# Expert output biases applied right after the first expert pair, with the hand-over from the expert phase to attention reordered and its waits narrowed

A Trainium2 kernel in raw Bass, reviewed for correctness before it was run.

## The reference

~~~python
import numpy as np
import jax
import jax.numpy as jnp
def _softmax(x, axis=-1):
    return jax.nn.softmax(x, axis=axis)
def _gelu(x):
    return jax.nn.gelu(x, approximate=True)
def _silu(x):
    return jax.nn.silu(x)
def _sigmoid(x):
    return jax.nn.sigmoid(x)
def _layernorm(x, axis=-1, eps=1e-05):
    m = jnp.mean(x, axis=axis, keepdims=True)
    v = jnp.var(x, axis=axis, keepdims=True)
    return (x - m) / jnp.sqrt(v + eps)
def _scatter_add(tgt, idx, src, axis=0):
    return tgt.at[idx].add(src)
def _segment_sum(src, seg, n):
    return jax.ops.segment_sum(src, seg, n)
kernel_name = 'mk_prb_d1_jaxref_r8_3fcf5b'
def setup_inputs(seed: int=0):
    np.random.seed(seed)
    _w = jnp.asarray
    def _L0_attn_setup():
        import math
        import jax, jax.numpy as jnp
        import numpy as np
        NUM_HEADS = 32
        NUM_KV_HEADS = 8
        HEAD_DIM = 128
        HIDDEN = 512
        ROPE_THETA = 500000.0
        ROPE_FACTOR = 8.0
        HIGH_FF = 4.0
        LOW_FF = 1.0
        ORIG_MAX_POS = 1024
        def _llama3_inv_freq():
            inv = 1.0 / ROPE_THETA ** (np.arange(0, HEAD_DIM, 2, dtype=np.float32) / HEAD_DIM)
            wavelen = 2.0 * np.pi / inv
            low_wl = ORIG_MAX_POS / LOW_FF
            high_wl = ORIG_MAX_POS / HIGH_FF
            inv_scaled = np.where(wavelen > low_wl, inv / ROPE_FACTOR, inv)
            smooth = (ORIG_MAX_POS / wavelen - LOW_FF) / (HIGH_FF - LOW_FF)
            smoothed = (1.0 - smooth) / ROPE_FACTOR * inv + smooth * inv
            is_medium = (wavelen <= low_wl) & (wavelen >= high_wl)
            return jnp.asarray(np.where(is_medium, smoothed, inv_scaled), dtype=jnp.float32)
        def _rotate_half(x):
            h = x.shape[-1] // 2
            return jnp.concatenate([-x[..., h:], x[..., :h]], axis=-1)
        key = jax.random.key(seed)
        ks = jax.random.split(key, 5)
        s = 0.02
        return {'x': jax.random.normal(ks[0], (1, 256, HIDDEN), dtype=jnp.float32), 'Wq': jax.random.normal(ks[1], (NUM_HEADS * HEAD_DIM, HIDDEN), dtype=jnp.float32) * s, 'Wk': jax.random.normal(ks[2], (NUM_KV_HEADS * HEAD_DIM, HIDDEN), dtype=jnp.float32) * s, 'Wv': jax.random.normal(ks[3], (NUM_KV_HEADS * HEAD_DIM, HIDDEN), dtype=jnp.float32) * s, 'Wo': jax.random.normal(ks[4], (HIDDEN, NUM_HEADS * HEAD_DIM), dtype=jnp.float32) * s}
    _L0_attn_in = _L0_attn_setup()
    def _L0_ffn_setup():
        import jax, jax.numpy as jnp
        import numpy as np
        DIM = 512
        INTER = 128
        E = 16
        GROUPS = 4
        LIM = 2
        K = 2
        SHARED_INTER = 2 * INTER
        SCALE = 1.0
        key = jax.random.key(seed)
        ks = jax.random.split(key, 16)
        def n(k, shape, s=0.02):
            return jax.random.normal(k, shape, jnp.float32) * s
        return {'x': jax.random.normal(ks[0], (1, 256, DIM), jnp.float32), 'router_w': n(ks[1], (DIM, E)), 'router_b': n(ks[2], (E,)), 'router_bias': n(ks[3], (E,), 1.0), 'ew1': n(ks[4], (E, DIM, INTER)), 'eb1': n(ks[5], (E, INTER)), 'ew2': n(ks[6], (E, DIM, INTER)), 'eb2': n(ks[7], (E, INTER)), 'ew3': n(ks[8], (E, INTER, DIM)), 'eb3': n(ks[9], (E, DIM)), 'sw1': n(ks[10], (DIM, SHARED_INTER)), 'sb1': n(ks[11], (SHARED_INTER,)), 'sw2': n(ks[12], (DIM, SHARED_INTER)), 'sb2': n(ks[13], (SHARED_INTER,)), 'sw3': n(ks[14], (SHARED_INTER, DIM)), 'sb3': n(ks[15], (DIM,))}
    _L0_ffn_in = _L0_ffn_setup()
    _d = {'L0_attn_x': _L0_attn_in['x'], 'L0_attn_Wq': _L0_attn_in['Wq'], 'L0_attn_Wk': _L0_attn_in['Wk'], 'L0_attn_Wv': _L0_attn_in['Wv'], 'L0_attn_Wo': _L0_attn_in['Wo'], 'L0_ffn_router_w': _L0_ffn_in['router_w'], 'L0_ffn_router_b': _L0_ffn_in['router_b'], 'L0_ffn_router_bias': _L0_ffn_in['router_bias'], 'L0_ffn_ew1': _L0_ffn_in['ew1'], 'L0_ffn_eb1': _L0_ffn_in['eb1'], 'L0_ffn_ew2': _L0_ffn_in['ew2'], 'L0_ffn_eb2': _L0_ffn_in['eb2'], 'L0_ffn_ew3': _L0_ffn_in['ew3'], 'L0_ffn_eb3': _L0_ffn_in['eb3'], 'L0_ffn_sw1': _L0_ffn_in['sw1'], 'L0_ffn_sb1': _L0_ffn_in['sb1'], 'L0_ffn_sw2': _L0_ffn_in['sw2'], 'L0_ffn_sb2': _L0_ffn_in['sb2'], 'L0_ffn_sw3': _L0_ffn_in['sw3'], 'L0_ffn_sb3': _L0_ffn_in['sb3']}
    _x0 = _d['L0_attn_x']
    _d['L0_attn_x'] = jax.random.normal(jax.random.fold_in(jax.random.key(seed), 1), (2, 512, 512), dtype=_x0.dtype)
    del _x0
    return _d
def reference(L0_attn_x, L0_attn_Wq, L0_attn_Wk, L0_attn_Wv, L0_attn_Wo, L0_ffn_router_w, L0_ffn_router_b, L0_ffn_router_bias, L0_ffn_ew1, L0_ffn_eb1, L0_ffn_ew2, L0_ffn_eb2, L0_ffn_ew3, L0_ffn_eb3, L0_ffn_sw1, L0_ffn_sb1, L0_ffn_sw2, L0_ffn_sb2, L0_ffn_sw3, L0_ffn_sb3):
    def _L0_attn_ref(x, Wq, Wk, Wv, Wo):
        import math
        import jax, jax.numpy as jnp
        import numpy as np
        NUM_HEADS = 32
        NUM_KV_HEADS = 8
        HEAD_DIM = 128
        HIDDEN = 512
        ROPE_THETA = 500000.0
        ROPE_FACTOR = 8.0
        HIGH_FF = 4.0
        LOW_FF = 1.0
        ORIG_MAX_POS = 1024
        def _llama3_inv_freq():
            inv = 1.0 / ROPE_THETA ** (np.arange(0, HEAD_DIM, 2, dtype=np.float32) / HEAD_DIM)
            wavelen = 2.0 * np.pi / inv
            low_wl = ORIG_MAX_POS / LOW_FF
            high_wl = ORIG_MAX_POS / HIGH_FF
            inv_scaled = np.where(wavelen > low_wl, inv / ROPE_FACTOR, inv)
            smooth = (ORIG_MAX_POS / wavelen - LOW_FF) / (HIGH_FF - LOW_FF)
            smoothed = (1.0 - smooth) / ROPE_FACTOR * inv + smooth * inv
            is_medium = (wavelen <= low_wl) & (wavelen >= high_wl)
            return jnp.asarray(np.where(is_medium, smoothed, inv_scaled), dtype=jnp.float32)
        def _rotate_half(x):
            h = x.shape[-1] // 2
            return jnp.concatenate([-x[..., h:], x[..., :h]], axis=-1)
        B, T, _ = x.shape
        G = NUM_HEADS // NUM_KV_HEADS
        q = jnp.einsum('bth,oh->bto', x, Wq).reshape(B, T, NUM_HEADS, HEAD_DIM).transpose(0, 2, 1, 3)
        k = jnp.einsum('bth,oh->bto', x, Wk).reshape(B, T, NUM_KV_HEADS, HEAD_DIM).transpose(0, 2, 1, 3)
        v = jnp.einsum('bth,oh->bto', x, Wv).reshape(B, T, NUM_KV_HEADS, HEAD_DIM).transpose(0, 2, 1, 3)
        inv_freq = _llama3_inv_freq()
        pos = jnp.arange(T, dtype=jnp.float32)
        freqs = pos[:, None] * inv_freq[None, :]
        emb = jnp.concatenate([freqs, freqs], axis=-1)
        cos, sin = (jnp.cos(emb), jnp.sin(emb))
        q = q * cos + _rotate_half(q) * sin
        k = k * cos + _rotate_half(k) * sin
        qg = q.reshape(B, NUM_KV_HEADS, G, T, HEAD_DIM)
        scale = 1.0 / math.sqrt(HEAD_DIM)
        scores = jnp.einsum('bkgtd,bksd->bkgts', qg, k) * scale
        causal = jnp.tril(jnp.ones((T, T), dtype=bool))
        scores = jnp.where(causal, scores, -jnp.inf)
        attn = jax.nn.softmax(scores, axis=-1)
        out = jnp.einsum('bkgts,bksd->bkgtd', attn, v)
        out = out.reshape(B, NUM_HEADS, T, HEAD_DIM).transpose(0, 2, 1, 3).reshape(B, T, NUM_HEADS * HEAD_DIM)
        return jnp.einsum('bto,ho->bth', out, Wo)
    def _L0_ffn_ref(x, router_w, router_b, router_bias, ew1, eb1, ew2, eb2, ew3, eb3, sw1, sb1, sw2, sb2, sw3, sb3):
        import jax, jax.numpy as jnp
        import numpy as np
        DIM = 512
        INTER = 128
        E = 16
        GROUPS = 4
        LIM = 2
        K = 2
        SHARED_INTER = 2 * INTER
        SCALE = 1.0
        shape = x.shape
        xt = x.reshape(-1, DIM)
        T = xt.shape[0]
        logits = xt @ router_w + router_b
        scores = jax.nn.softmax(logits.astype(jnp.float32), axis=-1) + router_bias
        g = scores.reshape(T, GROUPS, E // GROUPS)
        _, gidx = jax.lax.top_k(g.max(axis=-1), LIM)
        keep = jnp.zeros((T, GROUPS), bool).at[jnp.arange(T)[:, None], gidx].set(True)
        masked = jnp.where(keep[:, :, None], g, -jnp.inf).reshape(T, E)
        _, idx = jax.lax.top_k(masked, K)
        vals = (jnp.take_along_axis(scores, idx, axis=1) * SCALE).astype(x.dtype)
        gate = jnp.zeros((T, E), x.dtype).at[jnp.arange(T)[:, None], idx].add(vals)
        def step(y, p):
            w1, b1, w2, b2, w3, b3, ge = p
            h = jax.nn.silu(xt @ w1 + b1) * (xt @ w2 + b2)
            return (y + ge[:, None] * (h @ w3 + b3), None)
        y, _ = jax.lax.scan(step, jnp.zeros_like(xt), (ew1, eb1, ew2, eb2, ew3, eb3, gate.T))
        z = jax.nn.silu(xt @ sw1 + sb1) * (xt @ sw2 + sb2) @ sw3 + sb3
        return (y + z).reshape(shape)
    x = L0_attn_x
    xn = _layernorm(x, axis=-1)
    x = x + _L0_attn_ref(xn, L0_attn_Wq, L0_attn_Wk, L0_attn_Wv, L0_attn_Wo) + _L0_ffn_ref(xn, L0_ffn_router_w, L0_ffn_router_b, L0_ffn_router_bias, L0_ffn_ew1, L0_ffn_eb1, L0_ffn_ew2, L0_ffn_eb2, L0_ffn_ew3, L0_ffn_eb3, L0_ffn_sw1, L0_ffn_sb1, L0_ffn_sw2, L0_ffn_sb2, L0_ffn_sw3, L0_ffn_sb3)
    return x
_drawn_inputs = setup_inputs
def setup_inputs(seed=0):
    import zlib
    import numpy as np
    out = dict(_drawn_inputs(seed))
    spreads = {}
    factors = {'L0_attn_Wq': 4.271,
     'L0_attn_Wk': 4.181,
     'L0_ffn_router_w': 8.0,
     'L0_ffn_router_b': 184.084,
     'L0_ffn_eb1': 8.0,
     'L0_ffn_eb2': 8.0,
     'L0_ffn_sb1': 36.075,
     'L0_ffn_sb2': 34.934,
     'L0_ffn_sb3': 2.862}
    for name, (base, spread) in spreads.items():
        noise = np.random.default_rng([zlib.crc32(name.encode()), seed]).standard_normal(out[name].shape)
        drawn = base * np.exp(spread * noise) if base else spread * noise
        out[name] = jnp.asarray(drawn.astype(out[name].dtype))
    for name, factor in factors.items():
        out[name] = (out[name] * factor).astype(out[name].dtype)
    return out
~~~

## The kernel before

This version passed the check below.

Parts that the change does not touch are left out, as marked.

~~~python
from contextlib import ExitStack
import numpy as np
import concourse.bass as bass
from concourse import mybir
F32 = mybir.dt.float32
F32R = mybir.dt.float32r
BF16 = mybir.dt.bfloat16
ALU = mybir.AluOpType
ACT = mybir.ActivationFunctionType
AX_X = mybir.AxisListType.X
P = 128
B, T, D = 2, 512, 512
TB = T // P
NB = B * TB
HC = D // P
HEADS, KV = 32, 8
G = HEADS // KV
E, GROUPS, TOPG, TOPK = 16, 4, 2, 2
EG = E // GROUPS
SLOTS = E + 2
PAIRS = SLOTS // 2
EPS = 1e-5
BIG = 3.0e38
MASKED = -1.0e38
TR_BANKS, ROUTE_BANK, GATE_BANKS = (5, 6), 7, (4, 5)
LT_BANKS = (3, 4)
UP_BANKS, LIN_BANKS, DOWN_BANKS = (0, 1), (2, 3), (4, 5, 6, 7)
B3_BANKS = UP_BANKS + LIN_BANKS
S_BANKS, PROJ_BANK, OUT_BANK, PT_BANKS, OT_BANK = (0, 1, 2), 3, 4, (5, 6), 7
FIRST_Q_BANKS, FIRST_KV_BANKS, FIRST_KT_BANK = (3, 0, 1, 2), (4, 5), 6
SHARE = [((0, 1), (2, 3)), ((0, 1), (2, 3)), ((0,), (1,), (2,), (3,)), ((0,), (1,), (2,), (3,))]
HALVES = [((0,), (1,)), ((0,), (1,)), ((0, 1), (2, 3)), ((0, 1), (2, 3))]
USES = 12
USE0 = [0, 2, 4, 8]
TRS = 10
TR0 = [0, 1, 3, 6]
Q_SLOT, Q_ORDER = (4, 0, 1, 3), (1, 2, 4, 6)
K_SLOT, K_ORDER, V_SLOT, V_ORDER = 2, 3, 4, 5
def wait_count(eng, sem, value):
    if not isinstance(value, int) or value > 0:
        eng.wait_ge(sem, value)
def count(per_step, g, b, k):
    return (2 * per_step) * g + (per_step * b + k)
def block_before(g, b, i, n=1):
    i -= n
    return (g, b, i) if i >= 0 else (g, 0, i + TB) if b else (g - 1, 1, i + TB)
def build(nc, x, wq, wk, wv, wo, experts, eb3, router_w, router_b, router_bias,
          q_cos, q_sin, k_rot, out):
    gate_rows = nc.dram_tensor("gate_rows", (E, B * T), F32).ap()
    xt = x.rearrange("(n p) d -> n p d", p=P)
    ot = out.rearrange("(n p) d -> n p d", p=P)
    with ExitStack() as ctx:
        def sb(name, shape, dt=F32, stack=ctx):
            return stack.enter_context(nc.sbuf_tensor(name, shape, dt))
        def sem(name):
            return ctx.enter_context(nc.semaphore(name))
# ... lines 57 to 62 left out
        bank = [ctx.enter_context(nc.psum_tensor(f"bank{i}", [P, 512], F32)) for i in range(8)]
# ... lines 64 to 144 left out
        q_psum, q_turned, q_summed, q_hi_ok, q_split = (sem(n) for n in ("q_psum", "q_turned", "q_summed", "q_hi_ok", "q_split"))
        kv_psum, k_turned, k_summed, v_hi_ok, v_split = (sem(n) for n in ("kv_psum", "k_turned", "k_summed", "v_hi_ok", "v_split"))
        kT_psum, kT_hi_ok, kT_split = sem("kT_psum"), sem("kT_hi_ok"), sem("kT_split")
        s_psum, max_ok, exps_ok, rsum_ok, prob_ok = (sem(n) for n in ("s_psum", "max_ok", "exps_ok", "rsum_ok", "prob_ok"))
        pT_psum, pT_hi_ok, pT_split, pv_done = (sem(n) for n in ("pT_psum", "pT_hi_ok", "pT_split", "pv_done"))
        oT_hi_ok, oT_split, o_psum, o_added = (sem(n) for n in ("oT_hi_ok", "oT_split", "o_psum", "o_added"))
        stored = sem("stored")
        pool_free = sem("pool_free")
        block = ctx.enter_context(nc.Block())
        EXPERTS_DONE = NB
        @block.sync
        def _(sp):
            def load(slot, src):
                sp.dma_start(raw[:, slot, :], src).then_inc(raw_in[slot], 16)
            for n in range(NB):
                sp.dma_start(y[:, n, :], xt[n]).then_inc(x_in[n], 16)
            sp.dma_start(rw[:, :, :], router_w.rearrange("(c p) e -> p c e", p=P)).then_inc(small_in, 16)
            sp.dma_start(rb[:, 0, :], router_b.partition_broadcast(P)).then_inc(small_in, 16)
            sp.dma_start(rb[:, 1, :], router_bias.partition_broadcast(P)).then_inc(small_in, 16)
            sp.wait_ge(b3_zero, 1)
            sp.dma_start(b3[0:E + 1, :], eb3).then_inc(small_in, 16)
            for s in range(2):
                sp.dma_start(eraw[:, s, :], experts[s]).then_inc(eraw_in[s], 16)
            sp.wait_ge(gT_copied, 1)
            sp.dma_start(gate_rows, gT[0:E, :]).then_inc(gate_stored, 16)
            sp.wait_ge(gate_stored, 16)
            for h in range(G):
                load(Q_SLOT[h], wq[h])
            load(K_SLOT, wk[0])
            with sp.Fori(1, PAIRS) as q:
                for s in range(2):
                    sp.wait_ge(ew_split, 6 * q + (s - 1))
                    sp.dma_start(eraw[:, s, :], experts[bass.ds(2 * q + s, 1), :, :].rearrange("a p n -> (a p) n"))\
                      .then_inc(eraw_in[s], 16)
                for s in range(2):
                    sp.wait_ge(lin_ok, 4 * q + (s - 1))
                    sp.dma_start(gate[:, s, :], gate_rows[bass.ds(2 * q + (s - 2), 1), :].partition_broadcast(P)
                                 .rearrange("p a t -> p (a t)")).then_inc(gate_in[s], 16)
            sp.wait_ge(w_split, 1)
            load(V_SLOT, wv[0])
            sp.wait_ge(b3_added, EXPERTS_DONE)
            sp.dma_start(qc[:, :], q_cos).then_inc(tables_in, 16)
            sp.dma_start(qs[:, :], q_sin).then_inc(tables_in, 16)
            sp.dma_start(kr[:, :, :, :], k_rot).then_inc(tables_in, 16)
            def key_head(g, more):
                def row(t, n):
                    return t[bass.ds(n, 1), :, :].rearrange("a p n -> (a p) n")
                for c, order in enumerate((Q_ORDER[1], Q_ORDER[2], K_ORDER, Q_ORDER[3])):
                    sp.wait_ge(w_split, 6 * g + order)
                    load(c, row(wo, G * g + c))
                if more:
                    sp.wait_ge(w_split, 6 * g + V_ORDER)
                    load(Q_SLOT[0], row(wq, G * g + G))
                    sp.wait_ge(wo_split, 4 * g + 1)
                    load(Q_SLOT[1], row(wq, G * g + (G + 1)))
# ... lines 200 to 203 left out
                    load(Q_SLOT[3], row(wq, G * g + (G + 3)))
                    sp.wait_ge(w_split, 6 * g + (6 + Q_ORDER[0]))
                    load(V_SLOT, row(wv, g + 1))
            with sp.Fori(0, KV - 1) as g:
# ... lines 208 to 214 left out
        def _(pool):
# ... lines 216 to 228 left out
            def split(hi, lo, src, hi_ok, lo_ok, n):
                nc.gpsimd.tensor_scalar(hi, src, 1.0, 1.0, ALU.mult, ALU.mult).then_inc(hi_ok, 1)
                pool.wait_ge(hi_ok, n)
                nc.gpsimd.tensor_tensor(lo, src, hi.bitcast(F32), ALU.subtract).then_inc(lo_ok, 1)
            def expert_weights(q):
                for s in range(2):
                    pool.wait_ge(eraw_in[s], 16 * q + 16)
                    wait_count(pool, up_psum, 4 * q + (s - 1))
                    wait_count(pool, silu_ok, 4 * q + (s - 1))
                    wait_count(pool, lin_ok, 4 * q + (s - 1))
                    pool.sem_inc(pool_free, 1)
                    nc.gpsimd.tensor_copy(ebias[:, s, :], eraw[:, s, 3 * D:3 * D + 2])
# ... lines 241 to 243 left out
                for s in range(2):
                    wait_count(pool, down_psum, 8 * q)
                    pool.sem_inc(pool_free, 1)
                    split(ew_hi[:, s, 2, :], ew_lo[:, s, 2, :], eraw[:, s, 2 * D:3 * D],
# ... lines 248 to 251 left out
            def add_q(g, b, h):
                pool.wait_ge(q_turned, count(4, g, b, h + 1))
                wait_count(pool, q_split, count(4, g, b, h))
                nc.gpsimd.tensor_tensor(rot[:, 2, :], rot[:, 0, :], rot[:, 1, :], ALU.add).then_inc(q_summed, 1)
            def add_k(g, b, i):
                pool.wait_ge(k_turned, count(2, g, b, i + 1))
                nc.gpsimd.tensor_tensor(ksum[:, 2 * i:2 * i + 2, :], krot[:, 0], krot[:, 1], ALU.add)\
                    .then_inc(k_summed, 1)
            def split_q(g, h, used):
                wait_count(pool, q_psum, used)
                pool.wait_ge(raw_in[Q_SLOT[h]], 32 * g + 16)
                pool.sem_inc(pool_free, 1)
                split(wq_hi[:, h, :], wq_lo[:, h, :], raw[:, Q_SLOT[h], :], w_hi_ok, w_split, 6 * g + Q_ORDER[h])
            def split_kv(g, kv, used):
                slot, order = ((K_SLOT, K_ORDER), (V_SLOT, V_ORDER))[kv]
                wait_count(pool, kv_psum, used)
                pool.wait_ge(raw_in[slot], 32 * g + (16, 32)[kv])
                pool.sem_inc(pool_free, 1)
                src = raw[:, slot, :].rearrange("p (c o) -> p c o", c=HC)
                split(wkv_hi[:, :, kv, :], wkv_lo[:, :, kv, :], src, w_hi_ok, w_split, 6 * g + order)
            def normalise(g, b, i):
                pool.wait_ge(rsum_ok, count(4, g, b, i + 1))
                pool.sem_inc(pool_free, 1)
                for h in range(G):
                    row = prob[:, i % 2, h, 0:P * (i + 1)]
                    last = nc.gpsimd.tensor_scalar(row, row, rsum[:, G * i + h:G * i + h + 1], 1.0, ALU.mult, ALU.mult)
                last.then_inc(prob_ok, 1)
            split_q(0, 0, 0)
            split_q(0, 1, 0)
            split_kv(0, 0, 0)
            split_q(0, 2, 0)
            split_kv(0, 1, 0)
            split_q(0, 3, 0)
            add_k(0, 0, 0)
            add_q(0, 0, 0)
            add_k(0, 0, 1)
            add_q(0, 0, 1)
            add_q(0, 0, 2)
            add_q(0, 0, 3)
            def step(g, b, more):
                ng, nb = (g, 1) if b == 0 else (g + 1, 0)
                feeds = more or b == 0
                for i in range(TB):
                    if feeds and i:
                        add_q(ng, nb, i - 1)
                    normalise(g, b, i)
                    if feeds and i < 2:
                        add_k(ng, nb, i)
                    if feeds and i == TB - 1:
                        add_q(ng, nb, i)
                    if more:
                        if (b, i) == (0, 1):
                            split_q(g + 1, 0, count(4, g, 1, 1))
                        if (b, i) == (0, 2):
                            split_q(g + 1, 1, count(4, g, 1, 2))
                            split_kv(g + 1, 0, count(2, g, 1, 2))
                        if (b, i) == (0, 3):
                            split_q(g + 1, 2, count(4, g, 1, 3))
                            split_kv(g + 1, 1, count(2, g, 1, 2))
                        if (b, i) == (1, 0):
                            split_q(g + 1, 3, count(4, g, 1, 4))
            with pool.Fori(0, KV - 1) as g:
                step(g, 0, True)
                step(g, 1, True)
            step(KV - 1, 0, False)
            step(KV - 1, 1, False)
        @block.scalar
        def _(act):
            act.wait_ge(var_ready, 1)
            nc.scalar.activation(lnt[:, 1, :], lnt[:, 0, :], ACT.Sqrt).then_inc(std_ready, 1)
            for n in range(B * HC):
                c, b = n % HC, n // HC
                act.wait_ge(xT_psum, n + 1)
                nc.scalar.activation(xT_hi[:, c, b * T:(b + 1) * T], bank[TR_BANKS[n % 2]][:, :], ACT.Copy)\
                    .then_inc(xT_hi_ok, 1)
            act.wait_ge(lT_psum, 1)
            for j in range(B):
                last = nc.scalar.activation(lT[:, j * T:(j + 1) * T], bank[LT_BANKS[j]][0:E, :], ACT.Copy)
            last.then_inc(lT_copied, 1)
            act.wait_ge(shifted_ok, 1)
            nc.scalar.activation(score, score, ACT.Exp).then_inc(exp_ok, 1)
            def gates_in_rows():
                act.wait_ge(gT_psum, 1)
                for j in range(2):
                    last = nc.scalar.activation(gT[:, j * T:(j + 1) * T], bank[GATE_BANKS[j]][:, :], ACT.Copy)
                last.then_inc(gT_copied, 1)
            def pair(q):
                for t in range(4):
                    s, b = t % 2, t // 2
                    act.wait_ge(up_psum, 4 * q + (t + 1))
                    wait_count(act, h_ok, 4 * q + (t - 1))
                    nc.scalar.activation(act_out[:, t % 2, :], bank[UP_BANKS[t % 2]][:, :], ACT.Silu,
                                         bias=ebias[:, s, 0:1]).then_inc(silu_ok, 1)
                    act.wait_ge(h_ok, 4 * q + (t + 1))
                    nc.scalar.activation(h_hi[:, s, b, :], hid[:, t % 2, :], ACT.Copy).then_inc(h_hi_ok, 1)
            pair(0)
            gates_in_rows()
            with act.Fori(1, PAIRS) as q:
                pair(q)
            act.wait_ge(b3_added, EXPERTS_DONE)
            def hi_q(g, b, h):
                act.wait_ge(q_summed, count(4, g, b, h + 1))
                nc.scalar.activation(q_hi[:, b, h, :], rot[:, 2, :], ACT.Copy).then_inc(q_hi_ok, 1)
            def hi_v(g, b, i, at=PROJ_BANK):
                act.wait_ge(k_turned, count(2, g, b, i + 1))
                if i == 0:
                    wait_count(act, pv_done, count(TRS, g, b, TR0[TB - 1] + 2 - 2 * TRS))
                src = bank[at].rearrange("p (n k o) -> p n k o", n=2, k=2)[:, :, 1, :]
                nc.scalar.activation(v_hi[:, b, 2 * i:2 * i + 2, :], src, ACT.Copy).then_inc(v_hi_ok, 1)
            def hi_kT(g, b, at=PROJ_BANK):
                act.wait_ge(kT_psum, count(1, g, b, 1))
                nc.scalar.activation(kT_hi[:, b, :], bank[at][:, :], ACT.Copy).then_inc(kT_hi_ok, 1)
            def exps(g, b, i, m):
                use = USE0[i] + m
                act.wait_ge(max_ok, count(USES, g, b, use + 1))
                for k, h in enumerate(SHARE[i][m]):
                    col = slice(G * i + h, G * i + h + 1)
# ... lines 369 to 372 left out
            def hi_oT(pg, pb, pi):
                act.wait_ge(pv_done, count(TRS, pg, pb, TR0[pi] + pi + 1))
                wait_count(act, o_psum, count(4 * G, pg, pb, G * (pi - 1)))
                nc.scalar.activation(oT_hi[:, pi % 2], bank[OT_BANK].rearrange("p (h t) -> p h t", h=G), ACT.Copy)\
                    .then_inc(oT_hi_ok, 1)
            def hi_pT(g, b, n):
                act.wait_ge(pT_psum, count(TRS, g, b, n + 1))
                wait_count(act, pv_done, count(TRS, g, b, n - 1))
                nc.scalar.activation(pT_hi[:, n % 2, :], bank[PT_BANKS[n % 2]][:, :], ACT.Copy).then_inc(pT_hi_ok, 1)
            hi_v(0, 0, 0, FIRST_KV_BANKS[0])
            hi_q(0, 0, 0)
            hi_v(0, 0, 1, FIRST_KV_BANKS[1])
            hi_q(0, 0, 1)
            hi_kT(0, 0, FIRST_KT_BANK)
            hi_q(0, 0, 2)
            hi_q(0, 0, 3)
            def hi_wo(g, c):
                if not isinstance(g, int) or g > 0:
                    act.wait_ge(o_psum, 32 * g + (c - 3))
                act.wait_ge(raw_in[c], 32 * g + 32)
                nc.scalar.activation(wo_hi[:, c, :], raw[:, c, :], ACT.Copy).then_inc(wo_hi_ok, 1)
            def slot(g, b, i, more, begun):
                following = (g, 1) if b == 0 else (g + 1, 0)
                feeds = more or b == 0
                last = block_before(g, b, i)
                values = [last[:2] + (TR0[last[2]] + j,) for j in range(last[2] + 1)] if begun else []
# ... lines 399 to 449 left out
        def _(dve):
            done = [0]
            def link(ins):
                done[0] += 1
                ins.then_inc(chain, 1)
# ... lines 455 to 465 left out
            var, std, inv, tmp = (lnt[:, k, :] for k in range(4))
            nc.vector.tensor_scalar(var, mv[:, :, 1], EPS, None, ALU.add).then_inc(var_ready, 1)
            dve.wait_ge(std_ready, 1)
            link(nc.vector.reciprocal(inv, std))
# ... lines 470 to 473 left out
            for n in range(NB):
                nc.vector.tensor_scalar(xn[:, n, :], y[:, n, :], mv[:, n, 0:1], inv[:, n:n + 1],
                                        ALU.subtract, ALU.mult).then_inc(xn_ready, 1)
            dve.wait_ge(small_in, 64)
            link(nc.vector.tensor_copy(rw_hi[:, :, :], rw[:, :, :]))
# ... lines 479 to 482 left out
            for n in range(B * HC):
# ... lines 484 to 486 left out
                nc.vector.tensor_tensor(xT_lo[:, c, span], bank[TR_BANKS[n % 2]][:, :], xT_hi[:, c, span].bitcast(F32),
                                        ALU.subtract).then_inc(xT_ok, 1)
            def hidden(q, t):
                s, b = t % 2, t // 2
# ... lines 491 to 497 left out
                nc.vector.scalar_tensor_tensor(h, bank[LIN_BANKS[t % 2]][:, :], ebias[:, s, 1:2],
                                               gate[:, s, b * T:(b + 1) * T], ALU.add, ALU.mult).then_inc(lin_ok, 1)
                dve.wait_ge(lin_ok, 4 * q + (t + 1))
                dve.wait_ge(silu_ok, 4 * q + (t + 1))
                nc.vector.tensor_tensor(h, h, act_out[:, t % 2, :], ALU.mult).then_inc(h_ok, 1)
                dve.wait_ge(h_hi_ok, 4 * q + (t + 1))
# ... lines 504 to 512 left out
            link(nc.vector.tensor_reduce(red[:, 0, :], score, AX_X, ALU.max))
            nc.vector.tensor_tensor(score, score, over_experts(red[:, 0, :]), ALU.subtract).then_inc(shifted_ok, 1)
            dve.wait_ge(exp_ok, 1)
            link(nc.vector.tensor_reduce(red[:, 1, :], score, AX_X, ALU.add))
            link(nc.vector.reciprocal(red[:, 2, :], red[:, 1, :]))
            link(nc.vector.tensor_tensor(score, score, over_experts(red[:, 2, :]), ALU.mult))
            link(nc.vector.tensor_tensor(score, score, over_blocks(rb[:, 1, :]), ALU.add))
            def top(result, v, n, k, between=lambda t: None):
                v_i = v.unsqueeze(3).broadcast_to([P, NB, n, n])
                v_j = v.unsqueeze(2).broadcast_to([P, NB, n, n])
# ... lines 523 to 540 left out
            link(nc.vector.tensor_tensor(masked_groups, masked_groups,
                                         grp[:, 2].unsqueeze(3).broadcast_to([P, NB, GROUPS, EG]), ALU.add))
            hidden(0, 0)
            top(chosen, masked, E, TOPK, between=lambda t: hidden(0, t))
            nc.vector.tensor_tensor(gates[:, :, 0:E], score, chosen, ALU.mult).then_inc(gates_ok, 1)
            def add_down(q, b):
                for k in range(TB):
                    n = TB * b + k
                    dve.wait_ge(down_psum, 8 * q + (n + 1))
                    nc.vector.tensor_tensor(y[:, n, :], y[:, n, :], bank[DOWN_BANKS[n % 4]][:, :], ALU.add)\
                        .then_inc(down_added, 1)
            hidden(0, 3)
            add_down(0, 0)
            with dve.Fori(1, PAIRS) as q:
                hidden(q, 0)
                hidden(q, 1)
                add_down(q - 1, 1)
                hidden(q, 2)
                hidden(q, 3)
                add_down(q, 0)
            link(nc.vector.tensor_copy(gT_hi[:, :], gT[:, :]))
            nc.vector.tensor_tensor(gT_lo[:, :], gT[:, :], gT_hi[:, :].bitcast(F32), ALU.subtract).then_inc(gT_ok, 1)
            add_down(PAIRS - 1, 1)
            for n in range(NB):
                dve.wait_ge(b3_psum, n + 1)
                nc.vector.tensor_tensor(y[:, n, :], y[:, n, :], bank[B3_BANKS[n % 4]][:, :], ALU.add)\
                    .then_inc(b3_added, 1)
            dve.wait_ge(tables_in, 48)
            def turn_q1(g, b, h, at=PROJ_BANK):
                dve.wait_ge(q_psum, count(4, g, b, h + 1))
                wait_count(dve, q_summed, count(4, g, b, h))
                nc.vector.tensor_tensor(rot[:, 0, :], bank[at][:, :], qc[:, :], ALU.mult)
            def turn_q2(g, b, h, at=PROJ_BANK):
                q = bank[at]
                nc.vector.tensor_tensor(rot[0:64, 1, :], q[64:128, :], qs[64:128, :], ALU.mult)
                nc.vector.tensor_tensor(rot[64:128, 1, :], q[0:64, :], qs[0:64, :], ALU.mult).then_inc(q_turned, 1)
            def lo_q(g, b, h):
                dve.wait_ge(q_hi_ok, count(4, g, b, h + 1))
                nc.vector.tensor_tensor(q_lo[:, b, h, :], rot[:, 2, :], q_hi[:, b, h, :].bitcast(F32), ALU.subtract)\
# ... lines 580 to 590 left out
            def lo_v(g, b, i, at=PROJ_BANK):
                src = bank[at].rearrange("p (n k o) -> p n k o", n=2, k=2)[:, :, 1, :]
                dve.wait_ge(v_hi_ok, count(2, g, b, i + 1))
                nc.vector.tensor_tensor(v_lo[:, b, 2 * i:2 * i + 2, :], src, v_hi[:, b, 2 * i:2 * i + 2, :].bitcast(F32),
                                        ALU.subtract).then_inc(v_split, 1)
            def lo_kT(g, b, at=PROJ_BANK):
                dve.wait_ge(kT_hi_ok, count(1, g, b, 1))
                nc.vector.tensor_tensor(kT_lo[:, b, :], bank[at][:, :], kT_hi[:, b, :].bitcast(F32),
                                        ALU.subtract).then_inc(kT_split, 1)
            def maxima(g, b, i, m):
                heads = SHARE[i][m]
# ... lines 602 to 609 left out
            def lo_oT(pg, pb, pi):
                dve.wait_ge(oT_hi_ok, count(4, pg, pb, pi + 1))
                nc.vector.tensor_tensor(oT_lo[:, pi % 2], bank[OT_BANK].rearrange("p (h t) -> p h t", h=G),
                                        oT_hi[:, pi % 2].bitcast(F32), ALU.subtract).then_inc(oT_split, 1)
            def add_out(pg, pb, pi):
                dve.wait_ge(o_psum, count(4 * G, pg, pb, G * (pi + 1)))
                n = TB * pb + pi
                nc.vector.tensor_tensor(y[:, n, :], y[:, n, :], bank[OUT_BANK][:, :], ALU.add).then_inc(o_added, 1)
            def lo_pT(g, b, n):
                dve.wait_ge(pT_hi_ok, count(TRS, g, b, n + 1))
                nc.vector.tensor_tensor(pT_lo[:, n % 2, :], bank[PT_BANKS[n % 2]][:, :],
                                        pT_hi[:, n % 2, :].bitcast(F32), ALU.subtract).then_inc(pT_split, 1)
            turn_k(0, 0, 0, FIRST_KV_BANKS[0])
            turn_q1(0, 0, 0, FIRST_Q_BANKS[0])
            turn_q2(0, 0, 0, FIRST_Q_BANKS[0])
            lo_v(0, 0, 0, FIRST_KV_BANKS[0])
            turn_k(0, 0, 1, FIRST_KV_BANKS[1])
            lo_q(0, 0, 0)
            turn_q1(0, 0, 1, FIRST_Q_BANKS[1])
            turn_q2(0, 0, 1, FIRST_Q_BANKS[1])
            lo_v(0, 0, 1, FIRST_KV_BANKS[1])
            lo_q(0, 0, 1)
            turn_q1(0, 0, 2, FIRST_Q_BANKS[2])
            turn_q2(0, 0, 2, FIRST_Q_BANKS[2])
            lo_kT(0, 0, FIRST_KT_BANK)
            lo_q(0, 0, 2)
            turn_q1(0, 0, 3, FIRST_Q_BANKS[3])
            turn_q2(0, 0, 3, FIRST_Q_BANKS[3])
            lo_q(0, 0, 3)
            def lo_wo(g, c):
                dve.wait_ge(wo_hi_ok, 4 * g + (c + 1))
                nc.vector.tensor_tensor(wo_lo[:, c, :], raw[:, c, :], wo_hi[:, c, :].bitcast(F32),
                                        ALU.subtract).then_inc(wo_split, 1)
            def slot(g, b, i, more, begun, begun2):
                following = (g, 1) if b == 0 else (g + 1, 0)
                feeds = more or b == 0
                last = block_before(g, b, i)
                values = [last[:2] + (TR0[last[2]] + j,) for j in range(last[2] + 1)] if begun else []
                maxima(g, b, i, 0)
                if i == 0:
                    if begun:
                        lo_q(g, b, TB - 1)
                    for v in values[:2]:
                        lo_pT(*v)
                    maxima(g, b, 0, 1)
                    for v in values[2:3]:
                        lo_pT(*v)
                    inverse_sums(g, b, 0)
                    for v in values[3:]:
                        lo_pT(*v)
                    if feeds:
                        turn_k(*following, 0)
                        lo_v(*following, 0)
                if i == 1:
                    if feeds:
                        turn_q1(*following, 0)
                    lo_pT(*values[0])
                    if feeds:
                        turn_q2(*following, 0)
                    maxima(g, b, 1, 1)
                    if b == 0:
                        lo_wo(g, 0)
                    inverse_sums(g, b, 1)
                    if feeds:
                        turn_k(*following, 1)
                        lo_q(*following, 0)
                        lo_v(*following, 1)
                    if b == 0:
                        lo_wo(g, 1)
                if i >= 2:
# ... lines 680 to 683 left out
                    if feeds:
                        turn_q2(*following, i - 1)
                    lo_pT(*values[1])
                    maxima(g, b, i, 2)
                    for v in values[2:]:
                        lo_pT(*v)
                    maxima(g, b, i, 3)
                    if feeds and i == 2:
                        lo_kT(*following)
                    inverse_sums(g, b, i)
                    if feeds:
                        lo_q(*following, i - 1)
                if begun:
                    lo_oT(*last)
                if b == 0 and i == 1:
                    lo_wo(g, 2)
                    lo_wo(g, 3)
                if feeds and i == 3:
                    turn_q1(*following, 3)
                    turn_q2(*following, 3)
                if begun2:
                    add_out(*block_before(g, b, i, 2))
            def key_head(g, more, first=False):
                for n in range(B * TB):
                    slot(g, n // TB, n % TB, more, n > 0 or not first, n > 1 or not first)
            key_head(0, True, first=True)
            with dve.Fori(1, KV - 1) as g:
                key_head(g, True)
            key_head(KV - 1, False)
# ... lines 713 to 718 left out
        def _(pe):
# ... lines 720 to 747 left out
                last.then_inc(logits_ok, 1)
            def gates_in_rows():
                pe.wait_ge(gates_ok, 1)
                for n in range(NB):
                    last = nc.tensor.transpose(bank[GATE_BANKS[n // TB]][:, n % TB * P:(n % TB + 1) * P],
                                               gates[:, n, :], ident[:, :])
                last.then_inc(gT_psum, 1)
            def output_biases():
                pe.wait_ge(gT_ok, 1)
                pe.wait_ge(silu_ok, 4 * PAIRS)
                pe.wait_ge(lin_ok, 4 * PAIRS)
                for n in range(NB):
                    cols = slice(n * P, (n + 1) * P)
                    wait_count(pe, b3_added, n - 3)
                    product(bank[B3_BANKS[n % 4]][:, :],
                            [(gT_hi[:, cols], gT_lo[:, cols], b3_hi[:, :], b3_lo[:, :])]).then_inc(b3_psum, 1)
            def up(q, t):
                s, b = t % 2, t // 2
                span = slice(b * T, (b + 1) * T)
                if b == 0:
                    pe.wait_ge(ew_split, 6 * q + (2 + 2 * s))
                wait_count(pe, silu_ok, 4 * q + (t - 1))
                wait_count(pe, lin_ok, 4 * q + (t - 1))
                for m, banks in enumerate((UP_BANKS, LIN_BANKS)):
                    last = product(bank[banks[t % 2]][:, :],
# ... lines 773 to 775 left out
            def down(q, b):
# ... lines 777 to 779 left out
                for k in range(TB):
                    n = TB * b + k
                    wait_count(pe, down_added, 8 * q + (n - 3))
                    cols = slice(k * P, (k + 1) * P)
                    product(bank[DOWN_BANKS[n % 4]][:, :],
                            [(h_hi[:, s, b, cols], h_lo[:, s, b, cols], ew_hi[:, s, 2, :], ew_lo[:, s, 2, :])
                             for s in range(2)]).then_inc(down_psum, 1)
            up(0, 0)
            logits_by_token()
            pe.wait_ge(lT_copied, 1)
            up(0, 1)
            up(0, 2)
            up(0, 3)
            gates_in_rows()
            pe.wait_ge(gT_copied, 1)
            down(0, 0)
            with pe.Fori(1, PAIRS) as q:
                up(q, 0)
                up(q, 1)
                down(q - 1, 1)
                up(q, 2)
                up(q, 3)
                down(q, 0)
            down(PAIRS - 1, 1)
            output_biases()
            def project_q(g, b, h, c, weights, at=None):
                span = slice(b * T, (b + 1) * T)
                if c == 0 and weights:
                    pe.wait_ge(w_split, 6 * g + Q_ORDER[h])
                if c == 0 and at is None:
                    if h < 2:
                        pe.wait_ge(v_split, count(2, g, b, h + 1))
                    elif h == 2:
                        pe.wait_ge(kT_split, count(1, g, b, 1))
                    else:
# ... lines 815 to 821 left out
            def project_kv(g, b, i, k, weights, at=None):
                if weights and k == 0:
                    pe.wait_ge(w_split, 6 * g + V_ORDER)
                if at is None and k == 0:
                    pe.wait_ge(q_turned, count(4, g, b, i))
# ... lines 827 to 877 left out
            def project_out(pg, pb, pi, h, wo_of=None):
                if wo_of is not None:
                    pe.wait_ge(wo_split, 4 * wo_of + (h + 1))
                if h == 0:
                    pe.wait_ge(oT_split, count(4, pg, pb, pi + 1))
                    wait_count(pe, o_added, count(4, pg, pb, pi))
                dst, k = bank[OUT_BANK][:, :], pi % 2
                nc.tensor.matmul(dst, oT_lo[:, k, h], wo_hi[:, h, :], start=h == 0, stop=False)
                nc.tensor.matmul(dst, oT_hi[:, k, h], wo_lo[:, h, :], start=False, stop=False)
                last = nc.tensor.matmul(dst, oT_hi[:, k, h], wo_hi[:, h, :], start=False, stop=h == G - 1)
                last.then_inc(o_psum, 1)
            pe.wait_ge(b3_added, EXPERTS_DONE)
            project_kv(0, 0, 0, 0, True, FIRST_KV_BANKS[0])
            project_kv(0, 0, 0, 1, True, FIRST_KV_BANKS[0])
            for h in range(G):
                if h == 1:
                    project_kv(0, 0, 1, 0, True, FIRST_KV_BANKS[1])
                    project_kv(0, 0, 1, 1, True, FIRST_KV_BANKS[1])
                for c in range(HC):
                    project_q(0, 0, h, c, True, FIRST_Q_BANKS[h])
                if h == 2:
                    transpose_k(0, 0, FIRST_KT_BANK)
            def slot(g, b, i, more, begun, begun2):
                ng, nb = (g, 1) if b == 0 else (g + 1, 0)
                last, last2 = block_before(g, b, i), block_before(g, b, i, 2)
                steps_q, steps_kv, steps_out = [], [], []
                if more or b == 0:
                    steps_q = [lambda c=c: project_q(ng, nb, i, c, b == 1) for c in range(HC)]
                    if i < 2:
                        steps_kv = [lambda k=k: project_kv(ng, nb, i, k, b == 1) for k in range(2)]
                    elif i == 2:
                        steps_kv = [lambda: transpose_k(ng, nb)]
                if begun2:
                    wo_of = g if b == 0 and i == 2 else None
                    steps_out = [lambda h=h: project_out(*last2, h, wo_of) for h in range(G)]
                out, kv, q = steps_out, steps_kv, steps_q
                if i == 0:
                    ahead, between = out[:2], [[], out[2:3], kv[:1], kv[1:]]
                    rest = out[3:] + q
                elif i == 1:
                    ahead, between, rest = [], [out[:2] + kv], out[2:] + q
                elif i == 2:
                    ahead, between, rest = [], [out[:2], kv], out[2:] + q
                else:
                    ahead, between, rest = [], [out[:1], q[:1], q[1:2]], q[2:] + out[1:]
                n = last[2] + 1 if begun else 0
                scores(g, b, i, 0)
                for j in range(min(2, n)):
                    transpose_p(*last, j)
                for work in ahead:
                    work()
                scores(g, b, i, 1)
                for j in range(len(between)):
                    for work in between[j]:
                        work()
                    if j < n:
# ... lines 934 to 971 left out
def kernel(L0_attn_x, L0_attn_Wq, L0_attn_Wk, L0_attn_Wv, L0_attn_Wo, L0_ffn_router_w, L0_ffn_router_b,
# ... lines 973 to 1006 left out
    args = [nc.dram_tensor(k, a.shape, mybir.dt.from_np(a.dtype), kind="ExternalInput").ap()
            for k, a in arrays.items()]
    result = nc.dram_tensor("result", (B * T, D), F32, kind="ExternalOutput").ap()
# ... lines 1010 to 1013 left out
~~~

## The change

The rewrite shortens the serial stretch between the expert loop and attention. The gate-weighted output biases are multiplied and added to `y` right after the first expert pair instead of at the end. The first attention projections then start as soon as the up and linear banks are free, with only the banks of the last down products held back by `down_added`. V weights are split before the third query head, so the K/V projections can go first. The first-projection banks, the queues' issue order and a few steady-state steps are rearranged to match.

~~~diff
--- before.py
+++ after.py
@@ -26,17 +26,17 @@
 LT_BANKS = (3, 4)
 UP_BANKS, LIN_BANKS, DOWN_BANKS = (0, 1), (2, 3), (4, 5, 6, 7)
 B3_BANKS = UP_BANKS + LIN_BANKS
 S_BANKS, PROJ_BANK, OUT_BANK, PT_BANKS, OT_BANK = (0, 1, 2), 3, 4, (5, 6), 7
-FIRST_Q_BANKS, FIRST_KV_BANKS, FIRST_KT_BANK = (3, 0, 1, 2), (4, 5), 6
+FIRST_Q_BANKS, FIRST_KV_BANKS, FIRST_KT_BANK = (0, 1, 4, 5), (2, 3), 6
 SHARE = [((0, 1), (2, 3)), ((0, 1), (2, 3)), ((0,), (1,), (2,), (3,)), ((0,), (1,), (2,), (3,))]
 HALVES = [((0,), (1,)), ((0,), (1,)), ((0, 1), (2, 3)), ((0, 1), (2, 3))]
 USES = 12
 USE0 = [0, 2, 4, 8]
 TRS = 10
 TR0 = [0, 1, 3, 6]
-Q_SLOT, Q_ORDER = (4, 0, 1, 3), (1, 2, 4, 6)
-K_SLOT, K_ORDER, V_SLOT, V_ORDER = 2, 3, 4, 5
+Q_SLOT, Q_ORDER = (4, 0, 1, 3), (1, 2, 5, 6)
+K_SLOT, K_ORDER, V_SLOT, V_ORDER = 2, 3, 4, 4
 def wait_count(eng, sem, value):
     if not isinstance(value, int) or value > 0:
         eng.wait_ge(sem, value)
 def count(per_step, g, b, k):
@@ -150,9 +150,9 @@
         oT_hi_ok, oT_split, o_psum, o_added = (sem(n) for n in ("oT_hi_ok", "oT_split", "o_psum", "o_added"))
         stored = sem("stored")
         pool_free = sem("pool_free")
         block = ctx.enter_context(nc.Block())
-        EXPERTS_DONE = NB
+        EXPERTS_DONE = NB * PAIRS
         @block.sync
         def _(sp):
             def load(slot, src):
                 sp.dma_start(raw[:, slot, :], src).then_inc(raw_in[slot], 16)
@@ -181,9 +181,9 @@
                     sp.dma_start(gate[:, s, :], gate_rows[bass.ds(2 * q + (s - 2), 1), :].partition_broadcast(P)
                                  .rearrange("p a t -> p (a t)")).then_inc(gate_in[s], 16)
             sp.wait_ge(w_split, 1)
             load(V_SLOT, wv[0])
-            sp.wait_ge(b3_added, EXPERTS_DONE)
+            sp.wait_ge(down_psum, EXPERTS_DONE)
             sp.dma_start(qc[:, :], q_cos).then_inc(tables_in, 16)
             sp.dma_start(qs[:, :], q_sin).then_inc(tables_in, 16)
             sp.dma_start(kr[:, :, :, :], k_rot).then_inc(tables_in, 16)
             def key_head(g, more):
@@ -278,10 +278,10 @@
                 last.then_inc(prob_ok, 1)
             split_q(0, 0, 0)
             split_q(0, 1, 0)
             split_kv(0, 0, 0)
+            split_kv(0, 1, 0)
             split_q(0, 2, 0)
-            split_kv(0, 1, 0)
             split_q(0, 3, 0)
             add_k(0, 0, 0)
             add_q(0, 0, 0)
             add_k(0, 0, 1)
@@ -305,10 +305,10 @@
                         if (b, i) == (0, 2):
                             split_q(g + 1, 1, count(4, g, 1, 2))
                             split_kv(g + 1, 0, count(2, g, 1, 2))
                         if (b, i) == (0, 3):
+                            split_kv(g + 1, 1, count(2, g, 1, 2))
                             split_q(g + 1, 2, count(4, g, 1, 3))
-                            split_kv(g + 1, 1, count(2, g, 1, 2))
                         if (b, i) == (1, 0):
                             split_q(g + 1, 3, count(4, g, 1, 4))
             with pool.Fori(0, KV - 1) as g:
                 step(g, 0, True)
@@ -347,9 +347,8 @@
             pair(0)
             gates_in_rows()
             with act.Fori(1, PAIRS) as q:
                 pair(q)
-            act.wait_ge(b3_added, EXPERTS_DONE)
             def hi_q(g, b, h):
                 act.wait_ge(q_summed, count(4, g, b, h + 1))
                 nc.scalar.activation(q_hi[:, b, h, :], rot[:, 2, :], ACT.Copy).then_inc(q_hi_ok, 1)
             def hi_v(g, b, i, at=PROJ_BANK):
@@ -379,10 +378,10 @@
                 act.wait_ge(pT_psum, count(TRS, g, b, n + 1))
                 wait_count(act, pv_done, count(TRS, g, b, n - 1))
                 nc.scalar.activation(pT_hi[:, n % 2, :], bank[PT_BANKS[n % 2]][:, :], ACT.Copy).then_inc(pT_hi_ok, 1)
             hi_v(0, 0, 0, FIRST_KV_BANKS[0])
+            hi_v(0, 0, 1, FIRST_KV_BANKS[1])
             hi_q(0, 0, 0)
-            hi_v(0, 0, 1, FIRST_KV_BANKS[1])
             hi_q(0, 0, 1)
             hi_kT(0, 0, FIRST_KT_BANK)
             hi_q(0, 0, 2)
             hi_q(0, 0, 3)
@@ -549,23 +548,24 @@
                     dve.wait_ge(down_psum, 8 * q + (n + 1))
                     nc.vector.tensor_tensor(y[:, n, :], y[:, n, :], bank[DOWN_BANKS[n % 4]][:, :], ALU.add)\
                         .then_inc(down_added, 1)
             hidden(0, 3)
+            dve.wait_ge(gT_copied, 1)
+            link(nc.vector.tensor_copy(gT_hi[:, :], gT[:, :]))
+            nc.vector.tensor_tensor(gT_lo[:, :], gT[:, :], gT_hi[:, :].bitcast(F32), ALU.subtract).then_inc(gT_ok, 1)
             add_down(0, 0)
+            for n in range(NB):
+                dve.wait_ge(b3_psum, n + 1)
+                nc.vector.tensor_tensor(y[:, n, :], y[:, n, :], bank[B3_BANKS[n % 4]][:, :], ALU.add)\
+                    .then_inc(b3_added, 1)
             with dve.Fori(1, PAIRS) as q:
                 hidden(q, 0)
                 hidden(q, 1)
                 add_down(q - 1, 1)
                 hidden(q, 2)
                 hidden(q, 3)
                 add_down(q, 0)
-            link(nc.vector.tensor_copy(gT_hi[:, :], gT[:, :]))
-            nc.vector.tensor_tensor(gT_lo[:, :], gT[:, :], gT_hi[:, :].bitcast(F32), ALU.subtract).then_inc(gT_ok, 1)
             add_down(PAIRS - 1, 1)
-            for n in range(NB):
-                dve.wait_ge(b3_psum, n + 1)
-                nc.vector.tensor_tensor(y[:, n, :], y[:, n, :], bank[B3_BANKS[n % 4]][:, :], ALU.add)\
-                    .then_inc(b3_added, 1)
             dve.wait_ge(tables_in, 48)
             def turn_q1(g, b, h, at=PROJ_BANK):
                 dve.wait_ge(q_psum, count(4, g, b, h + 1))
                 wait_count(dve, q_summed, count(4, g, b, h))
@@ -619,24 +619,17 @@
                 dve.wait_ge(pT_hi_ok, count(TRS, g, b, n + 1))
                 nc.vector.tensor_tensor(pT_lo[:, n % 2, :], bank[PT_BANKS[n % 2]][:, :],
                                         pT_hi[:, n % 2, :].bitcast(F32), ALU.subtract).then_inc(pT_split, 1)
             turn_k(0, 0, 0, FIRST_KV_BANKS[0])
-            turn_q1(0, 0, 0, FIRST_Q_BANKS[0])
-            turn_q2(0, 0, 0, FIRST_Q_BANKS[0])
             lo_v(0, 0, 0, FIRST_KV_BANKS[0])
             turn_k(0, 0, 1, FIRST_KV_BANKS[1])
-            lo_q(0, 0, 0)
-            turn_q1(0, 0, 1, FIRST_Q_BANKS[1])
-            turn_q2(0, 0, 1, FIRST_Q_BANKS[1])
             lo_v(0, 0, 1, FIRST_KV_BANKS[1])
-            lo_q(0, 0, 1)
-            turn_q1(0, 0, 2, FIRST_Q_BANKS[2])
-            turn_q2(0, 0, 2, FIRST_Q_BANKS[2])
-            lo_kT(0, 0, FIRST_KT_BANK)
-            lo_q(0, 0, 2)
-            turn_q1(0, 0, 3, FIRST_Q_BANKS[3])
-            turn_q2(0, 0, 3, FIRST_Q_BANKS[3])
-            lo_q(0, 0, 3)
+            for h in range(G):
+                turn_q1(0, 0, h, FIRST_Q_BANKS[h])
+                turn_q2(0, 0, h, FIRST_Q_BANKS[h])
+                if h == 2:
+                    lo_kT(0, 0, FIRST_KT_BANK)
+                lo_q(0, 0, h)
             def lo_wo(g, c):
                 dve.wait_ge(wo_hi_ok, 4 * g + (c + 1))
                 nc.vector.tensor_tensor(wo_lo[:, c, :], raw[:, c, :], wo_hi[:, c, :].bitcast(F32),
                                         ALU.subtract).then_inc(wo_split, 1)
@@ -644,8 +637,10 @@
                 following = (g, 1) if b == 0 else (g + 1, 0)
                 feeds = more or b == 0
                 last = block_before(g, b, i)
                 values = [last[:2] + (TR0[last[2]] + j,) for j in range(last[2] + 1)] if begun else []
+                if feeds and i == 1:
+                    turn_q1(*following, 0)
                 maxima(g, b, i, 0)
                 if i == 0:
                     if begun:
                         lo_q(g, b, TB - 1)
@@ -661,12 +656,10 @@
                         turn_k(*following, 0)
                         lo_v(*following, 0)
                 if i == 1:
                     if feeds:
-                        turn_q1(*following, 0)
+                        turn_q2(*following, 0)
                     lo_pT(*values[0])
-                    if feeds:
-                        turn_q2(*following, 0)
                     maxima(g, b, 1, 1)
                     if b == 0:
                         lo_wo(g, 0)
                     inverse_sums(g, b, 1)
@@ -692,16 +685,16 @@
                         lo_kT(*following)
                     inverse_sums(g, b, i)
                     if feeds:
                         lo_q(*following, i - 1)
+                if feeds and i == 3:
+                    turn_q1(*following, 3)
+                    turn_q2(*following, 3)
                 if begun:
                     lo_oT(*last)
                 if b == 0 and i == 1:
                     lo_wo(g, 2)
                     lo_wo(g, 3)
-                if feeds and i == 3:
-                    turn_q1(*following, 3)
-                    turn_q2(*following, 3)
                 if begun2:
                     add_out(*block_before(g, b, i, 2))
             def key_head(g, more, first=False):
                 for n in range(B * TB):
@@ -753,10 +746,10 @@
                                                gates[:, n, :], ident[:, :])
                 last.then_inc(gT_psum, 1)
             def output_biases():
                 pe.wait_ge(gT_ok, 1)
-                pe.wait_ge(silu_ok, 4 * PAIRS)
-                pe.wait_ge(lin_ok, 4 * PAIRS)
+                pe.wait_ge(silu_ok, 4)
+                pe.wait_ge(lin_ok, 4)
                 for n in range(NB):
                     cols = slice(n * P, (n + 1) * P)
                     wait_count(pe, b3_added, n - 3)
                     product(bank[B3_BANKS[n % 4]][:, :],
@@ -792,17 +785,18 @@
             up(0, 3)
             gates_in_rows()
             pe.wait_ge(gT_copied, 1)
             down(0, 0)
+            output_biases()
+            pe.wait_ge(b3_added, NB)
             with pe.Fori(1, PAIRS) as q:
                 up(q, 0)
                 up(q, 1)
                 down(q - 1, 1)
                 up(q, 2)
                 up(q, 3)
                 down(q, 0)
             down(PAIRS - 1, 1)
-            output_biases()
             def project_q(g, b, h, c, weights, at=None):
                 span = slice(b * T, (b + 1) * T)
                 if c == 0 and weights:
                     pe.wait_ge(w_split, 6 * g + Q_ORDER[h])
@@ -885,19 +879,21 @@
                 nc.tensor.matmul(dst, oT_lo[:, k, h], wo_hi[:, h, :], start=h == 0, stop=False)
                 nc.tensor.matmul(dst, oT_hi[:, k, h], wo_lo[:, h, :], start=False, stop=False)
                 last = nc.tensor.matmul(dst, oT_hi[:, k, h], wo_hi[:, h, :], start=False, stop=h == G - 1)
                 last.then_inc(o_psum, 1)
-            pe.wait_ge(b3_added, EXPERTS_DONE)
+            pe.wait_ge(silu_ok, 4 * PAIRS)
+            pe.wait_ge(lin_ok, 4 * PAIRS)
             project_kv(0, 0, 0, 0, True, FIRST_KV_BANKS[0])
             project_kv(0, 0, 0, 1, True, FIRST_KV_BANKS[0])
             for h in range(G):
-                if h == 1:
+                if h == 0:
                     project_kv(0, 0, 1, 0, True, FIRST_KV_BANKS[1])
                     project_kv(0, 0, 1, 1, True, FIRST_KV_BANKS[1])
+                if h == 2:
+                    pe.wait_ge(down_added, EXPERTS_DONE)
+                    transpose_k(0, 0, FIRST_KT_BANK)
                 for c in range(HC):
                     project_q(0, 0, h, c, True, FIRST_Q_BANKS[h])
-                if h == 2:
-                    transpose_k(0, 0, FIRST_KT_BANK)
             def slot(g, b, i, more, begun, begun2):
                 ng, nb = (g, 1) if b == 0 else (g + 1, 0)
                 last, last2 = block_before(g, b, i), block_before(g, b, i, 2)
                 steps_q, steps_kv, steps_out = [], [], []
@@ -910,17 +906,19 @@
                 if begun2:
                     wo_of = g if b == 0 and i == 2 else None
                     steps_out = [lambda h=h: project_out(*last2, h, wo_of) for h in range(G)]
                 out, kv, q = steps_out, steps_kv, steps_q
-                if i == 0:
-                    ahead, between = out[:2], [[], out[2:3], kv[:1], kv[1:]]
+                if i == 0 and not begun:
+                    ahead, between, rest = kv, [], q
+                elif i == 0:
+                    ahead, between = out[:2], [[], kv[:1], kv[1:], out[2:3]]
                     rest = out[3:] + q
                 elif i == 1:
                     ahead, between, rest = [], [out[:2] + kv], out[2:] + q
                 elif i == 2:
                     ahead, between, rest = [], [out[:2], kv], out[2:] + q
                 else:
-                    ahead, between, rest = [], [out[:1], q[:1], q[1:2]], q[2:] + out[1:]
+                    ahead, between, rest = [], [out[:1], q[:1], q[1:]], out[1:]
                 n = last[2] + 1 if begun else 0
                 scores(g, b, i, 0)
                 for j in range(min(2, n)):
                     transpose_p(*last, j)
~~~

## The check

The check is the build for the chip, then a run in the instruction-level simulator with its race detector on. The run must end, and the outputs must be finite and agree with the reference within bounds. The ways it can end:

A. it passes
B. a data race: two accesses to the same memory (SBUF, PSUM or DRAM) that nothing orders, a PSUM bank conflict among them
C. a semaphore race: a wait that different increments can meet, or an increment or clear that is not ordered with a wait and can change what the wait sees
D. deadlock or hang: instructions wait on each other for ever, whether the build finds the cycle, the simulator stops, or the run times out
E. NaN or inf turns up in an output or on the way
F. wrong values: finite, but they differ from the reference by more than the check allows
G. a read of memory that was never written or still holds another tile's data, or an access out of bounds
H. the build refuses the kernel: no space, an operand or instruction that the hardware rules do not allow, or a check of the builder such as low-precision accumulation
I. the chip stops the program with an error

## The review, before the run

**Weight split order.** Pool now issues q0, q1, k, v, q2, q3, both up front and in `step`. That matches `Q_ORDER` (1, 2, 5, 6), `K_ORDER` 3 and `V_ORDER` 4, so the waits on `w_hi_ok` and `w_split` name the right split. The raw slots are refilled after orders 2, 5, 3, 6 for slots 0 to 3 and after 4 for slot 4, each of which is the last read of that slot. Safe.

**Expert counts.** `down_psum` and `down_added` each reach 9 × 8 = 72, which equals `NB * PAIRS`. The table loads wait for `down_psum` 72. By then PE has seen every hidden product, and only `add_down` on `y` and banks 4–7 remains. ACT lost its own wait, but `hi_v` waits for `k_turned`, which follows `tables_in`, which follows `down_psum`. Safe.

**First projection banks.**
- Banks 0–3 are taken after `silu_ok` and `lin_ok` reach 36.
- Banks 4, 5 and 6 are taken after `pe.wait_ge(down_added, EXPERTS_DONE)`.
- Score banks 0 and 1 held q0 and q1, which are finished by `q_split` 2.
- Bank 2 held the first K/V half. Bank 3 held the second, and its next use waits for `q_turned` 4, after `lo_v`.
- Banks 4 and 5 next serve output and P transposes, well after `q_split` 4.

**Deadlock.** The new start order was walked as DVE k0, v0, k1, v1, then each q; Pool k0, q0, k1, q1; ACT v0, v1, q0, q1, kT. Every wait points backwards. In slot 1 the early `turn_q1` needs only PE's slot 0 `rest`. In slot 3 all of `q` precedes `out[1:]`, and only `c == 0` waits. `between` still has as many entries as transposes. No cycle found.

**Bias banks.** `output_biases` waits for `silu_ok` 4 and `lin_ok` 4, so banks 0–3 have been read. They are recycled through `b3_added` n−3, and `pe.wait_ge(b3_added, NB)` protects them before `up(1, 0)`. `gT_hi` now waits for `gT_copied`. The allocations of `gT_hi` and `gT_lo` are not shown, so an overlay with live expert buffers cannot be excluded, but it looks unlikely.

**`y`, the least trusted place.** `add_down(0, 0)` writes `y[:, 0..3, :]`. The bias loop directly after it reads and rewrites the same four blocks, also on the vector engine.

The only wait before the first bias add is `dve.wait_ge(b3_psum, n + 1)`. PE reaches that product after `gT_ok` (raised before `add_down`), `silu_ok` 4 and `lin_ok` 4. `wait_count(pe, b3_added, n - 3)` emits nothing for n = 0..3. In `down(0, 0)`, `wait_count(pe, down_added, 8 * q + (n - 3))` is also at most 0. So PE has observed no `down_added`, and DVE never waits for it itself. No semaphore orders the four `down` writes before bias adds 0..3.

The old position was covered. `down(8, 1)` made PE wait for `down_added` up to 68, which covers blocks 0–3. For blocks 4–7, PE's wait for `b3_added` 1 implied that the preceding adds had finished. Blocks 4–7 are also fine now, since pair 0 has not yet added to them, and later `add_down` calls follow `b3_added` 8.

The Trainium skill's VectorE page says program order on that engine does not by itself make a read after write safe. The code agrees elsewhere: `link`, `dve.wait_ge(lin_ok, ...)` before the in-place product, and `pool.wait_ge(hi_ok, n)` in `split`. Three other instructions lie between each write and its read, and the simulated values would probably be right. A detector that works from semaphores would still report the pair. `dve.wait_ge(down_added, 4)` before the bias loop would close it.

**Numerics.** Only the order of fp32 additions into `y` changes, which is harmless.

Chances: A 0.33, B 0.53, C 0.03, D 0.04, E 0.01, F 0.03, G 0.02, H 0.01, I 0.00.
Forecast: B.

## The result

The version failed with a data race.

~~~text
RaceCondition: Single-core race (core 0)
READ(y) without proper synchronization with prior op WRITE(y) which is DVE instruction #84, but this READ is only synchronized with DVE instructions through #83.
Prior Instruction I-1615 : DVE TensorTensor wait:S[down_psum]>=1 out=[dt.float32@y_set:[[4096, 128], [1, 512]]] in=[dt.float32@y_set:[[4096, 128], [1, 512]], dt.float32@bank4_set:[[512, 128], [1, 512]]] op=AluOpType.add  update:S[down_added]++1
Current Instruction I-1623 : DVE TensorTensor wait:S[b3_psum]>=1 out=[dt.float32@y_set:[[4096, 128], [1, 512]]] in=[dt.float32@y_set:[[4096, 128], [1, 512]], dt.float32@bank0_set:[[512, 128], [1, 512]]] op=AluOpType.add  update:S[b3_added]++1
~~~

## The repair

A later version passed the same check. Against the failing version:

~~~diff
--- before.py
+++ after.py
@@ -547,18 +547,19 @@
                     n = TB * b + k
                     dve.wait_ge(down_psum, 8 * q + (n + 1))
                     nc.vector.tensor_tensor(y[:, n, :], y[:, n, :], bank[DOWN_BANKS[n % 4]][:, :], ALU.add)\
                         .then_inc(down_added, 1)
             hidden(0, 3)
             dve.wait_ge(gT_copied, 1)
             link(nc.vector.tensor_copy(gT_hi[:, :], gT[:, :]))
             nc.vector.tensor_tensor(gT_lo[:, :], gT[:, :], gT_hi[:, :].bitcast(F32), ALU.subtract).then_inc(gT_ok, 1)
             add_down(0, 0)
+            dve.wait_ge(down_added, TB)
             for n in range(NB):
                 dve.wait_ge(b3_psum, n + 1)
                 nc.vector.tensor_tensor(y[:, n, :], y[:, n, :], bank[B3_BANKS[n % 4]][:, :], ALU.add)\
                     .then_inc(b3_added, 1)
             with dve.Fori(1, PAIRS) as q:
                 hidden(q, 0)
                 hidden(q, 1)
                 add_down(q - 1, 1)
                 hidden(q, 2)
~~~

## Why

**The fault.** The change moves the bias loop on the vector engine from the end of the expert phase to directly behind `add_down(0, 0)`. Both pieces update `y` in place. `add_down(0, 0)` writes `y[:, n, :]` for n = 0 to 3 and raises `down_added`. The bias loop then reads and rewrites `y[:, n, :]` for n = 0 to 7. Its only wait is `dve.wait_ge(b3_psum, n + 1)`.

That wait orders the bias add behind the tensor engine, and behind vector work only as far as the tensor engine has waited for it. The printed tensor-engine waits that bear on this before the first bias product are these:

- In `down(0, 0)`, `wait_count(pe, down_added, 8 * q + (n - 3))` has values -3 to 0. `wait_count` emits nothing for a value that is not positive.
- In `output_biases`, `pe.wait_ge(gT_ok, 1)` is met by the `gT_lo` subtract, which stands just before `add_down(0, 0)` in vector order.
- `pe.wait_ge(lin_ok, 4)` is met by `hidden(0, 3)`. `pe.wait_ge(silu_ok, 4)` is met by the scalar engine, which by then has waited for no vector work later than that.
- `wait_count(pe, b3_added, n - 3)` emits nothing for n = 0 to 3.

The latest vector instruction known through `b3_psum` is therefore the `gT_lo` subtract. The message agrees. The earlier write waits for `S[down_psum]>=1`, reads `bank4` and is DVE instruction #84, which is `add_down(0, 0)` at k = 0. The read waits for `S[b3_psum]>=1` and uses `bank0`, which is bias add n = 0. It is synchronized "through #83", one short. By code order #83 is the `gT_lo` subtract, although the tool does not print it.

By the same count bias adds 1, 2 and 3 were unordered too. The tool reports only the first pair. Blocks 4 to 7 had no expert add yet, so they had no such partner.

**Why the old place passed.** There `down(PAIRS - 1, 1)` came first on the tensor engine. Its last wait was `down_added` ≥ 64 + 4 = 68, which covers the last adds to blocks 0 to 3. For block 4 onward the wait on `b3_added` ≥ 1 carried the order past `add_down(PAIRS - 1, 1)`. The old `gT_ok` covered blocks 0 to 3 as well, because the `gT_lo` subtract then stood behind the last `add_down(q, 0)`. In the new place `down(0, 0)` emits no wait on `down_added`, and the `gT_lo` subtract stands in front of `add_down(0, 0)`, so both sources of order for blocks 0 to 3 are gone.

**The repair.** It is one line, `dve.wait_ge(down_added, TB)`, between `add_down(0, 0)` and the bias loop. `TB` is 4. `add_down(0, 0)` gives exactly the first four increments, and in the printed code only `add_down` raises this semaphore. The value is reached only when all four writes to `y` have completed, so all four pairs are ordered. This is a real completion wait and not a way to silence the checker. It cannot block, because those four adds need only `down_psum` 1 to 4, which the tensor engine produces before it enters `output_biases`.

Nothing else differs in the repaired version. The new first-projection banks, `V_ORDER`, the weight-split order and the `down_added` wait before `transpose_k` passed unchanged, so they have nothing to do with the failure. The moved `gT_hi` and `gT_lo` split passed unchanged too, but its place had a part: behind `add_down(0, 0)`, its `gT_ok` would by the same count have carried the order of the four writes.

**Not settled.** No run shows whether the unsynchronized version computed wrong values.

## On a chip

Probably only the checker objects, though nothing guarantees the order. The Trainium skill's VectorE page reports stale same-engine reads between consecutive instructions with no semaphore, and says one intervening vector instruction removed them; by the code, three stand between each write to `y` and its read here. No chip run is shown.

## The review in hindsight

The review named the fault exactly and chose B. The deciding step was to ask what the tensor engine had observed before `b3_psum` rose, instead of accepting that both adds sit on one queue: "So PE has observed no `down_added`, and DVE never waits for it itself." It reached this by putting q = 0 and n = 0 to 3 into the `wait_count` values and seeing that none is emitted.

It then compared the old position, where the wait on `down_added` reached 68 and the wait on `b3_added` covered blocks 4 to 7, which explains why the same loop had passed before. It did not mention that the old `gT_ok` covered blocks 0 to 3 as well. Its proposed `dve.wait_ge(down_added, 4)` is the repair that later passed, since `TB` is 4. The places it called safe, among them the banks, the split order and the absence of a cycle, also stood unchanged in the passing version. That omission does not touch its verdict.

## What to carry to other kernels

When a read-modify-write loop is moved to another place on the same engine, count again which semaphores order it behind the previous writer of the same buffer. Order may have come indirectly, from another engine's bank-reuse waits, and those waits emit nothing on the first trip when their value is zero or below. If no wait the reader inherits covers the last write, wait on the writer's own completion semaphore, because program order on the vector engine does not count as synchronization.
